# Embedding lookups, pairwise feature dot products and a three-layer scoring network

A Trainium2 kernel in raw Bass, and a series of changes to it. Each change is traced through the code, then its result is given.

The kernel works through the batch in groups of 256 samples. Ten small tables are looked up on Tensor by multiplying table rows, split into `table_high` and `table_low`, with one-hot `match` tiles that Vector builds from `look_ids`; the other sixteen are gathered by GpSimd into `rows` and transposed by `turn`. Scalar moves both results and the dense features into `turned`, Tensor forms the pairwise products in `gram`, and Sync writes them to `scratch` and reads them back skewed into `pairs` (GpSimd reads the last group's last chunk) for `layer1`, `layer2` and `layer3`. Every engine runs its own program in a hand-made order; counted semaphores such as `mid_out`, `looked`, `tables_split` and `match_ready` order the shared buffers. The three `raw` slots used for loading tables lie over `grams`, `pairs` and `hidden1`, and `w1_dense_second` lies over `hidden2`.

## The inputs

The reference program's inputs, by name, type and shape:

~~~text
r_dense_features: float32 [2048, 128]
ids: int32 [2048, 26]
tbl_0: float32 [12500, 128]
tbl_1: float32 [12500, 128]
tbl_2: float32 [1250, 128]
tbl_3: float32 [125000, 128]
tbl_4: float32 [12500, 128]
tbl_5: float32 [12500, 128]
tbl_6: float32 [1250, 128]
tbl_7: float32 [12500, 128]
tbl_8: float32 [1000, 128]
tbl_9: float32 [1000, 128]
tbl_10: float32 [1000, 128]
tbl_11: float32 [1000, 128]
tbl_12: float32 [12500, 128]
tbl_13: float32 [1250, 128]
tbl_14: float32 [12500, 128]
tbl_15: float32 [1000, 128]
tbl_16: float32 [1000, 128]
tbl_17: float32 [1000, 128]
tbl_18: float32 [1000, 128]
tbl_19: float32 [1000, 128]
tbl_20: float32 [12500, 128]
tbl_21: float32 [12500, 128]
tbl_22: float32 [1250, 128]
tbl_23: float32 [1000, 128]
tbl_24: float32 [1000, 128]
tbl_25: float32 [1000, 128]
W_top1: float32 [607, 512]
b_top1: float32 [512]
W_top2: float32 [512, 256]
b_top2: float32 [256]
W_top3: float32 [256, 1]
~~~

## The kernel

This version passes the check below.

~~~python
import numpy as np
import concourse.bass as bass
from concourse import mybir
from contextlib import ExitStack
P = 128
D = 128
TABLES = 26
FEATURES = TABLES + 1
LOOKED = [8, 9, 10, 11, 15, 16, 17, 18, 19, 23]
GATHERED = [k for k in range(TABLES) if k not in LOOKED]
ORDER = [0] + [1 + k for k in LOOKED] + [1 + k for k in GATHERED]
LOOKS = len(LOOKED)
LOOK_PAIRS = LOOKS // 2
ID_SLOTS = 5
AHEAD = 6
FIRST_GATHERED = 1 + LOOKS
PARTS = 8
UNIT_OF = 4
UNITS = len(GATHERED) // UNIT_OF
N = 256
TILES = N // P
TURNS = TILES * UNITS
ROW = 32
QUADS = P // ROW
IN_QUAD = N // QUADS
STEPS = 4
IN_STEP = IN_QUAD // STEPS
BLOCK = P // QUADS
RAWS = 3
SPREAD = 112
SHIFTS = (FEATURES - 1) // 2
CHUNK_I = 9
CHUNKS = FEATURES // CHUNK_I
CHUNK_ROWS = CHUNK_I * SHIFTS
WIDTH = FEATURES + SHIFTS
BANK = 512
H1 = 512
H2 = 256
L1 = H1 // P
L2 = H2 // P
def build(nc, dense_t, index_t, look_rows_t, tables, w1_dense, w1_pairs, b1, w2, b2, w3, y):
    fp32, fp32r, int32 = mybir.dt.float32, mybir.dt.float32r, mybir.dt.int32
    ALU = mybir.AluOpType
    ACT = mybir.ActivationFunctionType
    batch = dense_t.shape[1]
    groups = batch // N
    table_rows = tables[LOOKED[0]].shape[0] // PARTS
    assert batch % N == 0 and all(tables[k].shape[0] == table_rows * PARTS for k in LOOKED)
    assert SPREAD < table_rows <= P and LOOKS % 2 == 0 and len(GATHERED) % UNIT_OF == 0 and FEATURES <= ROW
    assert TURNS == 8 and STEPS == 4 and LOOKS == 10 and AHEAD == 6 and groups > 3
    ctx = ExitStack()
    with ctx:
        def sbuf(name, shape, dt=fp32):
            return ctx.enter_context(nc.sbuf_tensor(name, shape, dt))
        def psum(name, shape):
            return ctx.enter_context(nc.psum_tensor(name, shape, fp32))
        def sem(name):
            return ctx.enter_context(nc.semaphore(name))
        table_high = sbuf("table_high", [P, LOOKS, PARTS, D], fp32r)
        table_low = sbuf("table_low", [P, LOOKS, PARTS, D], fp32r)
        match = [sbuf(f"match{b}", [P, PARTS, N], fp32r) for b in range(2)]
        look_ids = [sbuf(f"look_ids{b}", [P, 2, N], int32) for b in range(ID_SLOTS)]
        row_number = sbuf("row_number", [P, PARTS], int32)
        turned = [sbuf(f"turned{b}", [D, N * FEATURES + ROW - FEATURES]) for b in range(2)]
        rows = [sbuf(f"rows{b}", [P, len(GATHERED), D]) for b in range(2)]
        index = sbuf("index", [P, groups * TILES, len(GATHERED)], int32)
        grams = sbuf("grams", [P, FEATURES, IN_QUAD])
        pairs = sbuf("pairs", [P, 2, CHUNKS, N])
        hidden1 = sbuf("hidden1", [P, L1, N])
        hidden2 = sbuf("hidden2", [P, L2, N])
        dense = sbuf("dense", [D, batch])
        w1_dense_sum = sbuf("w1_dense_sum", [D, H1])
        w1_pairs_sb = sbuf("w1_pairs_sb", [P, CHUNKS, H1])
        w2_sb = sbuf("w2_sb", [P, L1, H2])
        w3_sb = sbuf("w3_sb", [P, L2])
        b1_sb = sbuf("b1_sb", [P, L1])
        b2_sb = sbuf("b2_sb", [P, L2])
        identity = sbuf("identity", [P, P])
        y_row = sbuf("y_row", [1, 2, N])
        raw = [place.rearrange("p a b -> p (a b)")[0:table_rows, 0:PARTS * D]
               for place in (grams[:], pairs[:].rearrange("p h c n -> p (h c) n"), hidden1[:])]
        w1_dense_second = hidden2[:].rearrange("p a b -> p (a b)")
        by_sample = [turned[b][:, 0:N * FEATURES].rearrange("d (n f) -> d n f", f=FEATURES) for b in range(2)]
        scratch = nc.dram_tensor("scratch", (QUADS, ROW, WIDTH, IN_QUAD), fp32).ap()
        look_ps = [psum(f"look_ps{b}", [P, 2, N]) for b in range(2)]
        mid_ps = [psum(f"mid_ps{b}", [P, BANK]) for b in range(3)]
        layer_ps = [psum(f"layer_ps{b}", [P, 2, N]) for b in range(2)]
        row_number_ps = psum("row_number_ps", [P, PARTS])
        index_in = sem("index_in")
        look_ids_in = [sem(f"look_ids_in{b}") for b in range(ID_SLOTS)]
        raw_in = [sem(f"raw_in{b}") for b in range(RAWS)]
        dense_in = sem("dense_in")
        w1_dense_in = sem("w1_dense_in")
        weights_in = sem("weights_in")
        gathered = [[sem(f"gathered{b}_{u}") for u in range(UNITS)] for b in range(2)]
        zeroed = sem("zeroed")
        identity_made = sem("identity_made")
        row_numbers_made = sem("row_numbers_made")
        row_numbers_copied = sem("row_numbers_copied")
        pads_zeroed = sem("pads_zeroed")
        tables_high = sem("tables_high")
        tables_split = sem("tables_split")
        weights_summed = sem("weights_summed")
        match_ready = sem("match_ready")
        look_done = sem("look_done")
        looked = sem("looked")
        dense_put = sem("dense_put")
        turn_done = sem("turn_done")
        gram_done = sem("gram_done")
        mid_out = sem("mid_out")
        scratch_in = sem("scratch_in")
        pairs_in = sem("pairs_in")
        last_chunk_in = sem("last_chunk_in")
        layer1_done = sem("layer1_done")
        hidden1_ready = sem("hidden1_ready")
        layer2_done = sem("layer2_done")
        hidden2_ready = sem("hidden2_ready")
        layer3_done = sem("layer3_done")
        y_copied = sem("y_copied")
        y_stored = [sem(f"y_stored{b}") for b in range(2)]
        SCRATCH_DMAS = 2 * 16
        PAIRS_DMAS = CHUNKS * QUADS * 16
        WEIGHT_DMAS = 5 * 16
        def after(eng, sem, count):
            if count > 0:
                eng.wait_ge(sem, count)
        def look_number(g, r):
            if g == 0:
                return 2 * r if r < AHEAD else AHEAD + r
            if g == 1 and r < AHEAD:
                return 2 * r + 1
            return LOOKS * g + r
        def pair_number(g, q):
            if g == 0:
                return 2 * q if q < AHEAD // 2 else AHEAD // 2 + q
            if g == 1 and q < AHEAD // 2:
                return 2 * q + 1
            return LOOK_PAIRS * g + q
        def pair_end(number):
            if number < AHEAD:
                return look_number(number % 2, number // 2 * 2 + 1) + 1
            return 2 * number + 2
        PERIOD = TURNS + STEPS
        def turn_number(g, k):
            if g == 0:
                return k
            first = TURNS + PERIOD * (g - 1)
            if k >= STEPS and g + 1 == groups:
                return first + (10, 11, 12, 13)[k - STEPS]
            return first + (2 * k + 1 if k < STEPS else k + STEPS)
        def gram_number(g, k):
            first = TURNS + PERIOD * g
            if g + 1 == groups:
                return first - PERIOD + (8, 9, 14, 15)[k]
            return first + 2 * k
        block = ctx.enter_context(nc.Block())
        def load_pairs(eng, g, c, signal):
            for s in range(QUADS):
                first = s * ROW * WIDTH + c * CHUNK_I * (WIDTH + 1) + 1
                skewed = bass.AP(scratch.tensor, first * IN_QUAD,
                                 [[(WIDTH + 1) * IN_QUAD, CHUNK_I], [IN_QUAD, SHIFTS], [1, IN_QUAD]])
                eng.dma_start(pairs[0:CHUNK_ROWS, g % 2, c, s * IN_QUAD:(s + 1) * IN_QUAD], skewed).then_inc(signal, 16)
        @block.sync
        def _(sp):
            def load_look_ids(g, q):
                number = pair_number(g, q)
                b = number % ID_SLOTS
                if number >= ID_SLOTS:
                    sp.wait_ge(match_ready, pair_end(number - ID_SLOTS))
                sp.dma_start(look_ids[b][:].rearrange("p r n -> p (r n)"),
                             look_rows_t[number:number + 1, :].broadcast_to([P, 2 * N])).then_inc(look_ids_in[b], 16)
            def load_raw(r):
                b = r % RAWS
                rows_of = tables[LOOKED[r]].rearrange("(p c) d -> p (c d)", c=PARTS)
                after(sp, tables_split, r - RAWS + 1)
                sp.dma_start(raw[b][0:SPREAD], rows_of[0:SPREAD]).then_inc(raw_in[b], 16)
                sp.dma_start(raw[b][SPREAD:table_rows], rows_of[SPREAD:table_rows]).then_inc(raw_in[b], 16)
            def repack(g):
                sp.wait_ge(mid_out, gram_number(g, STEPS - 1) + 1)
                after(sp, pairs_in, PAIRS_DMAS * g)
                flat = scratch.rearrange("s i j x -> (s i) j x")
                sp.dma_start(flat[:, 0:FEATURES], grams[:]).then_inc(scratch_in, 16)
                sp.dma_start(flat[:, FEATURES:WIDTH], grams[:, 0:SHIFTS]).then_inc(scratch_in, 16)
                sp.wait_ge(scratch_in, SCRATCH_DMAS * (g + 1))
                after(sp, layer1_done, 2 * (g - 1))
                for c in range(CHUNKS if g + 1 < groups else CHUNKS - 1):
                    load_pairs(sp, g, c, pairs_in)
            def store_y(g):
                sp.wait_ge(y_copied, g + 1)
                sp.dma_start(y[:, g * N:(g + 1) * N], y_row[:, g % 2, :]).then_inc(y_stored[g % 2], 16)
            load_raw(0)
            load_look_ids(0, 0)
            load_look_ids(1, 0)
            load_raw(1)
            load_raw(2)
            load_look_ids(0, 1)
            load_look_ids(1, 1)
            load_look_ids(0, 2)
            load_raw(3)
            load_raw(4)
            load_look_ids(1, 2)
            load_look_ids(0, 3)
            load_raw(5)
            load_raw(6)
            load_look_ids(0, 4)
            load_raw(7)
            load_look_ids(1, 3)
            load_raw(8)
            load_look_ids(1, 4)
            load_raw(9)
            sp.dma_start(dense[:], dense_t).then_inc(dense_in, 16)
            sp.dma_start(w1_dense_sum[:], w1_dense[:, 0, :]).then_inc(w1_dense_in, 16)
            sp.dma_start(w1_dense_second, w1_dense[:, 1, :]).then_inc(w1_dense_in, 16)
            sp.dma_start(w1_pairs_sb[0:CHUNK_ROWS], w1_pairs).then_inc(weights_in, 16)
            sp.dma_start(b1_sb[:], b1).then_inc(weights_in, 16)
            sp.dma_start(w2_sb[:], w2).then_inc(weights_in, 16)
            sp.dma_start(b2_sb[:], b2).then_inc(weights_in, 16)
            sp.dma_start(w3_sb[:], w3).then_inc(weights_in, 16)
            for q in range(AHEAD // 2):
                load_look_ids(2, q)
            for g in range(1, groups):
                if g + 1 < groups:
                    load_look_ids(g + 1, 3)
                repack(g - 1)
                if g + 1 < groups:
                    load_look_ids(g + 1, 4)
                if g >= 2 and g + 1 < groups:
                    store_y(g - 2)
                if g + 2 < groups:
                    for q in range(AHEAD // 2):
                        load_look_ids(g + 2, q)
            repack(groups - 1)
            store_y(groups - 3)
            store_y(groups - 2)
            store_y(groups - 1)
            for b in range(2):
                sp.wait_ge(y_stored[b], 16 * (groups // 2))
        @block.gpsimd
        def _(pool):
            nc.gpsimd.iota(row_number[:], pattern=[[1, PARTS]], base=0,
                           channel_multiplier=PARTS).then_inc(row_numbers_made, 1)
            nc.gpsimd.memset(identity[:], 0.0).then_inc(zeroed, 1)
            pool.wait_ge(zeroed, 1)
            nc.gpsimd.affine_select(out=identity[:], in_=identity[:], compare_op=ALU.not_equal, fill=1.0,
                                    base=0, pattern=[[-1, P]], channel_multiplier=1).then_inc(identity_made, 1)
            pool.wait_ge(index_in, 16)
            for j in range(groups * TILES):
                for u in range(UNITS):
                    after(pool, turn_done, UNITS * (j - 2) + u + 1)
                    for n in range(UNIT_OF):
                        at = u * UNIT_OF + n
                        pool.indirect_dma_start(
                            out=rows[j % 2][:, at, :], out_offset=None, in_=tables[GATHERED[at]],
                            in_offset=bass.IndirectOffsetOnAxis(ap=index[:, j, at:at + 1], axis=0),
                        ).then_inc(gathered[j % 2][u], 16)
            pool.wait_ge(scratch_in, SCRATCH_DMAS * groups)
            pool.wait_ge(layer1_done, 2 * (groups - 2))
            load_pairs(pool, groups - 1, CHUNKS - 1, last_chunk_in)
        @block.tensor
        def _(pe):
            def look(g, r):
                number, pair = look_number(g, r), pair_number(g, r // 2)
                if g == 0:
                    pe.wait_ge(tables_split, r + 1)
                after(pe, looked, pair - 1)
                pe.wait_ge(match_ready, number + 1)
                for c in range(PARTS):
                    for part in (table_high, table_low):
                        last = nc.tensor.matmul(look_ps[pair % 2][:, r % 2, :], part[0:table_rows, r, c, :],
                                                match[number % 2][0:table_rows, c, :],
                                                start=(c == 0 and part is table_high),
                                                stop=(c == PARTS - 1 and part is table_low))
                last.then_inc(look_done, 1)
            def turn(g, k):
                j, u = g * TILES + k // UNITS, k % UNITS
                number = turn_number(g, k)
                after(pe, mid_out, number - 2)
                pe.wait_ge(gathered[j % 2][u], 16 * UNIT_OF * (j // 2 + 1))
                for n in range(UNIT_OF):
                    last = nc.tensor.transpose(mid_ps[number % 3][:, n * P:(n + 1) * P],
                                               rows[j % 2][:, u * UNIT_OF + n, :], identity[:])
                last.then_inc(turn_done, 1)
            def gram(g, k):
                number = gram_number(g, k)
                if k == 0:
                    pe.wait_ge(mid_out, turn_number(g, TURNS - 1 if g + 1 < groups else UNITS - 1) + 1)
                    pe.wait_ge(looked, pair_number(g, LOOK_PAIRS - 1) + 1)
                    pe.wait_ge(dense_put, g + 1)
                if k == STEPS // TILES and g + 1 == groups:
                    pe.wait_ge(mid_out, turn_number(g, TURNS - 1) + 1)
                after(pe, mid_out, number - 2)
                for i in range(IN_STEP):
                    for s in range(QUADS):
                        x = k * IN_STEP + i
                        n = (x // BLOCK * P + s * BLOCK + x % BLOCK) * FEATURES
                        last = nc.tensor.matmul(
                            mid_ps[number % 3][s * ROW:(s + 1) * ROW, i * FEATURES:(i + 1) * FEATURES],
                            turned[g % 2][:, n:n + ROW], turned[g % 2][:, n:n + FEATURES], start=True, stop=True)
                last.then_inc(gram_done, 1)
            def layer1(g, o):
                if o == 0 and g + 1 < groups:
                    pe.wait_ge(pairs_in, PAIRS_DMAS * (g + 1))
                if o == 0 and g + 1 == groups:
                    pe.wait_ge(pairs_in, PAIRS_DMAS * (g + 1) - QUADS * 16)
                    pe.wait_ge(last_chunk_in, QUADS * 16)
                if o == 2:
                    after(pe, y_copied, g)
                nc.tensor.matmul(layer_ps[o // 2][:, o % 2, :], w1_dense_sum[:, o * P:(o + 1) * P],
                                 dense[:, g * N:(g + 1) * N], start=True, stop=False)
                for c in range(CHUNKS):
                    last = nc.tensor.matmul(layer_ps[o // 2][:, o % 2, :], w1_pairs_sb[0:CHUNK_ROWS, c, o * P:(o + 1) * P],
                                            pairs[0:CHUNK_ROWS, g % 2, c, :], start=False, stop=(c == CHUNKS - 1))
                if o % 2 == 1:
                    last.then_inc(layer1_done, 1)
            def layer2(g):
                pe.wait_ge(hidden1_ready, L1 * (g + 1))
                for o in range(L2):
                    for c in range(L1):
                        last = nc.tensor.matmul(layer_ps[0][:, o, :], w2_sb[:, c, o * P:(o + 1) * P], hidden1[:, c, :],
                                                start=(c == 0), stop=(c == L1 - 1))
                last.then_inc(layer2_done, 1)
            def layer3(g):
                pe.wait_ge(hidden2_ready, L2 * (g + 1))
                for c in range(L2):
                    last = nc.tensor.matmul(layer_ps[1][0:1, 0, :], w3_sb[:, c:c + 1], hidden2[:, c, :],
                                            start=(c == 0), stop=(c == L2 - 1))
                last.then_inc(layer3_done, 1)
            pe.wait_ge(identity_made, 1)
            pe.wait_ge(pads_zeroed, 2)
            for r in range(AHEAD):
                look(0, r)
                look(1, r)
                if r > 0:
                    turn(0, r - 1)
            look(0, 6)
            turn(0, 5)
            look(0, 7)
            turn(0, 6)
            look(0, 8)
            turn(0, 7)
            look(0, 9)
            pe.wait_ge(dense_in, 16)
            for g in range(1, groups - 1):
                if g == 2:
                    pe.wait_ge(weights_summed, 1)
                    pe.wait_ge(weights_in, WEIGHT_DMAS)
                gram(g - 1, 0)
                turn(g, 0)
                look(g, 6)
                if g >= 2:
                    layer1(g - 2, 0)
                    layer1(g - 2, 1)
                gram(g - 1, 1)
                turn(g, 1)
                look(g, 7)
                if g >= 2:
                    layer1(g - 2, 2)
                    layer1(g - 2, 3)
                gram(g - 1, 2)
                turn(g, 2)
                look(g, 8)
                if g >= 2:
                    layer2(g - 2)
                gram(g - 1, 3)
                turn(g, 3)
                look(g, 9)
                if g >= 2:
                    layer3(g - 2)
                turn(g, 4)
                look(g + 1, 0)
                look(g + 1, 1)
                turn(g, 5)
                look(g + 1, 2)
                turn(g, 6)
                look(g + 1, 3)
                turn(g, 7)
                look(g + 1, 4)
                look(g + 1, 5)
            g = groups - 1
            for k in range(STEPS):
                gram(g - 1, k)
                turn(g, k)
                look(g, AHEAD + k)
            layer1(g - 2, 0)
            layer1(g - 2, 1)
            gram(g, 0)
            layer1(g - 2, 2)
            gram(g, 1)
            turn(g, 4)
            turn(g, 5)
            turn(g, 6)
            turn(g, 7)
            layer1(g - 2, 3)
            gram(g, 2)
            layer2(g - 2)
            gram(g, 3)
            layer3(g - 2)
            for g in (groups - 2, groups - 1):
                for o in range(L1):
                    layer1(g, o)
                layer2(g)
                layer3(g)
        @block.vector
        def _(dve):
            def matches(g, r):
                number, pair = look_number(g, r), pair_number(g, r // 2)
                b = pair % ID_SLOTS
                if r % 2 == 0:
                    dve.wait_ge(look_ids_in[b], 16 * (pair // ID_SLOTS + 1))
                after(dve, look_done, number - 1)
                shape = [table_rows, PARTS, N]
                nc.vector.tensor_tensor(
                    match[number % 2][0:table_rows],
                    look_ids[b][0:table_rows, r % 2].unsqueeze(1).broadcast_to(shape),
                    row_number_ps[0:table_rows].unsqueeze(2).broadcast_to(shape),
                    ALU.is_equal).then_inc(match_ready, 1)
            def split_low(r):
                dve.wait_ge(tables_high, r + 1)
                nc.vector.tensor_tensor(table_low[0:table_rows, r].rearrange("p c d -> p (c d)"), raw[r % RAWS],
                                        table_high[0:table_rows, r].bitcast(fp32).rearrange("p c d -> p (c d)"),
                                        ALU.subtract).then_inc(tables_split, 1)
            dve.wait_ge(row_numbers_made, 1)
            nc.vector.tensor_copy(row_number_ps[:], row_number[:]).then_inc(row_numbers_copied, 1)
            for b in range(2):
                nc.vector.memset(turned[b][:, N * FEATURES:], 0.0).then_inc(pads_zeroed, 1)
            dve.wait_ge(row_numbers_copied, 1)
            for r in range(LOOKS):
                matches(0, r)
                split_low(r)
                if r < AHEAD:
                    matches(1, r)
            dve.wait_ge(w1_dense_in, 2 * 16)
            nc.vector.tensor_tensor(w1_dense_sum[:], w1_dense_sum[:], w1_dense_second, ALU.add).then_inc(weights_summed, 1)
            for g in range(1, groups):
                for r in range(AHEAD if g == 1 else 0, LOOKS):
                    matches(g, r)
        @block.scalar
        def _(act):
            def split_high(r):
                act.wait_ge(raw_in[r % RAWS], 2 * 16 * (r // RAWS + 1))
                nc.scalar.copy(table_high[0:table_rows, r].rearrange("p c d -> p (c d)"),
                               raw[r % RAWS]).then_inc(tables_high, 1)
            def take_look(g, pair):
                number = pair_number(g, pair)
                act.wait_ge(look_done, pair_end(number))
                nc.scalar.copy(by_sample[g % 2][:, :, 1 + 2 * pair:3 + 2 * pair],
                               look_ps[number % 2][:].rearrange("d f n -> d n f")).then_inc(looked, 1)
            def take_turned(g, k):
                tile, u = k // UNITS, k % UNITS
                act.wait_ge(turn_done, TURNS * g + k + 1)
                first = FIRST_GATHERED + u * UNIT_OF
                nc.scalar.copy(by_sample[g % 2][:, tile * P:(tile + 1) * P, first:first + UNIT_OF],
                               mid_ps[turn_number(g, k) % 3][:].rearrange("d (f x) -> d x f", f=UNIT_OF)).then_inc(mid_out, 1)
            def put_dense(g):
                nc.scalar.copy(by_sample[g % 2][:, :, 0].rearrange("d (t s x) -> d s t x", t=TILES, s=QUADS),
                               dense[:, g * N:(g + 1) * N].rearrange("d (s t x) -> d s t x", t=TILES, s=QUADS)).then_inc(
                                   dense_put, 1)
            def take_gram(g, k):
                act.wait_ge(gram_done, STEPS * g + k + 1)
                if k == 0:
                    after(act, scratch_in, SCRATCH_DMAS * g)
                nc.scalar.copy(grams[:, :, k * IN_STEP:(k + 1) * IN_STEP],
                               mid_ps[gram_number(g, k) % 3][:, 0:IN_STEP * FEATURES].rearrange(
                                   "p (x j) -> p j x", j=FEATURES)).then_inc(mid_out, 1)
            def relu1(g, half):
                act.wait_ge(layer1_done, 2 * g + half + 1)
                for o in (2 * half, 2 * half + 1):
                    nc.scalar.activation(hidden1[:, o, :], layer_ps[half][:, o % 2, :], ACT.Relu,
                                         bias=b1_sb[:, o:o + 1]).then_inc(hidden1_ready, 1)
            def relu2(g):
                act.wait_ge(layer2_done, g + 1)
                for o in range(L2):
                    nc.scalar.activation(hidden2[:, o, :], layer_ps[0][:, o, :], ACT.Relu,
                                         bias=b2_sb[:, o:o + 1]).then_inc(hidden2_ready, 1)
            def copy_y(g):
                act.wait_ge(layer3_done, g + 1)
                after(act, y_stored[g % 2], 16 * (g // 2))
                nc.scalar.copy(y_row[:, g % 2, :], layer_ps[1][0:1, 0, :]).then_inc(y_copied, 1)
            nc.scalar.dma_start(index[:].rearrange("p a b -> p (a b)"), index_t).then_inc(index_in, 16)
            for r in range(RAWS):
                split_high(r)
            for r in range(AHEAD):
                if r % 2 == 1:
                    take_look(0, r // 2)
                    take_look(1, r // 2)
                split_high(r + RAWS)
                if r > 0:
                    take_turned(0, r - 1)
            split_high(9)
            take_turned(0, 5)
            take_look(0, 3)
            take_turned(0, 6)
            take_turned(0, 7)
            take_look(0, 4)
            act.wait_ge(dense_in, 16)
            put_dense(0)
            act.wait_ge(tables_split, LOOKS)
            act.wait_ge(weights_summed, 1)
            act.wait_ge(weights_in, WEIGHT_DMAS)
            for g in range(1, groups - 1):
                take_gram(g - 1, 0)
                take_turned(g, 0)
                if g >= 2:
                    relu1(g - 2, 0)
                take_gram(g - 1, 1)
                take_turned(g, 1)
                take_look(g, 3)
                if g >= 2:
                    relu1(g - 2, 1)
                take_gram(g - 1, 2)
                take_turned(g, 2)
                if g >= 2:
                    relu2(g - 2)
                take_gram(g - 1, 3)
                take_turned(g, 3)
                take_look(g, 4)
                if g >= 2:
                    copy_y(g - 2)
                take_turned(g, 4)
                take_look(g + 1, 0)
                take_turned(g, 5)
                put_dense(g)
                take_turned(g, 6)
                take_look(g + 1, 1)
                take_turned(g, 7)
                take_look(g + 1, 2)
            g = groups - 1
            take_gram(g - 1, 0)
            take_turned(g, 0)
            take_gram(g - 1, 1)
            take_turned(g, 1)
            take_look(g, 3)
            take_gram(g - 1, 2)
            take_turned(g, 2)
            put_dense(g)
            take_gram(g - 1, 3)
            take_turned(g, 3)
            take_look(g, 4)
            relu1(g - 2, 0)
            take_gram(g, 0)
            take_gram(g, 1)
            take_turned(g, 4)
            take_turned(g, 5)
            take_turned(g, 6)
            take_turned(g, 7)
            relu1(g - 2, 1)
            take_gram(g, 2)
            relu2(g - 2)
            take_gram(g, 3)
            copy_y(g - 2)
            for g in (groups - 2, groups - 1):
                for half in range(2):
                    relu1(g, half)
                relu2(g)
                copy_y(g)
def kernel(**inputs):
    import concourse.bacc as bacc
    from concourse.bass_utils import run_bass_kernel_spmd
    a = {name: np.ascontiguousarray(value) for name, value in inputs.items()}
    w1, w2, w3 = a["W_top1"], a["W_top2"], a["W_top3"]
    batch = a["ids"].shape[0]
    groups = batch // N
    n_pairs = FEATURES * (FEATURES - 1) // 2
    w1_dense = np.stack([w1[:D], w1[D + n_pairs:]], axis=1)
    row_of = {}
    for i in range(FEATURES):
        for j in range(i + 1, FEATURES):
            row_of[i, j] = D + len(row_of)
    order = []
    for i in range(FEATURES):
        for s in range(1, SHIFTS + 1):
            one, two = ORDER[i], ORDER[(i + s) % FEATURES]
            order.append(row_of[min(one, two), max(one, two)])
    w1_pairs = w1[order].reshape(CHUNKS, CHUNK_ROWS, H1).transpose(1, 0, 2)
    index = a["ids"][:, GATHERED].reshape(batch // P, P, len(GATHERED)).transpose(1, 0, 2).reshape(P, -1)
    look_rows = a["ids"][:, LOOKED].reshape(groups, N, LOOK_PAIRS, 2).transpose(0, 2, 3, 1)
    opening = look_rows[0:2, 0:AHEAD // 2].transpose(1, 0, 2, 3).reshape(-1, 2 * N)
    look_rows = np.concatenate([opening, look_rows[0, AHEAD // 2:].reshape(-1, 2 * N),
                                look_rows[1, AHEAD // 2:].reshape(-1, 2 * N), look_rows[2:].reshape(-1, 2 * N)])
    dense_t = a["r_dense_features"].reshape(groups, TILES, QUADS, BLOCK, D).transpose(4, 0, 2, 1, 3).reshape(D, batch)
    arrays = {
        "dense_t": dense_t, "index": index, "look_rows": look_rows,
        **{f"table{k}": a[f"tbl_{k}"] for k in range(TABLES)},
        "w1_dense": w1_dense, "w1_pairs": w1_pairs, "b1": a["b_top1"].reshape(L1, P).T,
        "w2": w2.reshape(L1, P, H2).transpose(1, 0, 2), "b2": a["b_top2"].reshape(L2, P).T,
        "w3": w3.reshape(L2, P).T,
    }
    arrays = {name: np.ascontiguousarray(v) for name, v in arrays.items()}
    nc = bacc.Bacc("TRN2", target_bir_lowering=False, num_devices=1, dynamic_dma_scratch_size=4096)
    ap = {name: nc.dram_tensor(f"in_{name}", v.shape, mybir.dt.from_np(v.dtype), kind="ExternalInput").ap()
          for name, v in arrays.items()}
    y = nc.dram_tensor("out_y", (1, batch), mybir.dt.float32, kind="ExternalOutput").ap()
    build(nc, ap["dense_t"], ap["index"], ap["look_rows"], [ap[f"table{k}"] for k in range(TABLES)],
          ap["w1_dense"], ap["w1_pairs"], ap["b1"], ap["w2"], ap["b2"], ap["w3"], y)
    result = run_bass_kernel_spmd(nc, [{f"in_{name}": v for name, v in arrays.items()}], core_ids=[0])
    out = result.results[0]["out_y"].reshape(groups, QUADS, TILES, BLOCK)
    return np.ascontiguousarray(out.transpose(0, 2, 1, 3)).reshape(batch, 1)
~~~

## The check

Each version is built for the chip and then run in the instruction-level simulator with its race detector on. The run must end, and the outputs must be finite and agree with the reference within bounds. A version can fail by a data race (a PSUM bank conflict among them), a semaphore race, a deadlock, NaN or inf, wrong values, a read of memory that it has not written, or a refusal by the build. The simulator fills memory that was never written with NaN and refuses most reads of bytes that still belong to an earlier tile.

## Change 1, to the kernel above

~~~diff
--- before.py
+++ after.py
@@ -495,9 +495,10 @@
             act.wait_ge(dense_in, 16)
             put_dense(0)
             act.wait_ge(tables_split, LOOKS)
-            act.wait_ge(weights_summed, 1)
-            act.wait_ge(weights_in, WEIGHT_DMAS)
             for g in range(1, groups - 1):
+                if g == 2:
+                    act.wait_ge(weights_summed, 1)
+                    act.wait_ge(weights_in, WEIGHT_DMAS)
                 take_gram(g - 1, 0)
                 take_turned(g, 0)
                 if g >= 2:
~~~

The change moves Scalar's waits on `weights_summed` and `weights_in` from before its main loop to the start of that loop's `g == 2` pass. Two things are to be checked: whether everything Scalar issues in the `g == 1` pass is independent of those two semaphores, and whether `relu1` and `relu2` still come after the bias loads and after Vector's read of `w1_dense_second` in `hidden2`.

In the `g == 1` pass Scalar issues `take_gram(0, 0)` to `take_gram(0, 3)`, `take_turned(1, 0)` to `take_turned(1, 7)`, five `take_look` calls and `put_dense(1)`. `relu1`, `relu2` and `copy_y` sit under `if g >= 2:`. The pass reads PSUM and `dense`, and writes `grams` and `by_sample`. `act.wait_ge(dense_in, 16)` covers `dense`, and `act.wait_ge(tables_split, LOOKS)` covers `grams`, which is also `raw[0]`; both stay ahead of the loop. Neither moved semaphore guards a byte of this pass.

`groups > 3` puts 2 inside `range(1, groups - 1)`, so both waits are issued, at the top of that pass. `relu1(0, 0)`, `relu2(0)` and all later calls follow them in Scalar's program. `weights_in` at 80 covers five loads of 16, `b1_sb` and `b2_sb` among them. `weights_summed` at 1 is raised by Vector's add, the reader of `hidden2`. That add precedes `matches(1, 6)`, and the five loads precede `repack(0)`, so both counts arrive without Scalar's `g == 2` pass.

Verdict: it passes the check.

Result: the version passed the check.

## Change 2, on top of change 1

~~~diff
--- before.py
+++ after.py
@@ -39,7 +39,7 @@
 L1 = H1 // P
 L2 = H2 // P
 def build(nc, dense_t, index_t, look_rows_t, tables, w1_dense, w1_pairs, b1, w2, b2, w3, y):
-    fp32, fp32r, int32 = mybir.dt.float32, mybir.dt.float32r, mybir.dt.int32
+    fp32, fp32r, int32, int16 = mybir.dt.float32, mybir.dt.float32r, mybir.dt.int32, mybir.dt.int16
     ALU = mybir.AluOpType
     ACT = mybir.ActivationFunctionType
     batch = dense_t.shape[1]
@@ -59,7 +59,7 @@
         table_high = sbuf("table_high", [P, LOOKS, PARTS, D], fp32r)
         table_low = sbuf("table_low", [P, LOOKS, PARTS, D], fp32r)
         match = [sbuf(f"match{b}", [P, PARTS, N], fp32r) for b in range(2)]
-        look_ids = [sbuf(f"look_ids{b}", [P, 2, N], int32) for b in range(ID_SLOTS)]
+        look_ids = [sbuf(f"look_ids{b}", [P, 2, N], int16) for b in range(ID_SLOTS)]
         row_number = sbuf("row_number", [P, PARTS], int32)
         turned = [sbuf(f"turned{b}", [D, N * FEATURES + ROW - FEATURES]) for b in range(2)]
         rows = [sbuf(f"rows{b}", [P, len(GATHERED), D]) for b in range(2)]
@@ -86,10 +86,12 @@
         mid_ps = [psum(f"mid_ps{b}", [P, BANK]) for b in range(3)]
         layer_ps = [psum(f"layer_ps{b}", [P, 2, N]) for b in range(2)]
         row_number_ps = psum("row_number_ps", [P, PARTS])
+        first_index_in = sem("first_index_in")
         index_in = sem("index_in")
         look_ids_in = [sem(f"look_ids_in{b}") for b in range(ID_SLOTS)]
         raw_in = [sem(f"raw_in{b}") for b in range(RAWS)]
         dense_in = sem("dense_in")
+        dense_rest_in = sem("dense_rest_in")
         w1_dense_in = sem("w1_dense_in")
         weights_in = sem("weights_in")
         gathered = [[sem(f"gathered{b}_{u}") for u in range(UNITS)] for b in range(2)]
@@ -208,16 +210,19 @@
             load_raw(8)
             load_look_ids(1, 4)
             load_raw(9)
-            sp.dma_start(dense[:], dense_t).then_inc(dense_in, 16)
+            sp.dma_start(dense[:, 0:N], dense_t[:, 0:N]).then_inc(dense_in, 16)
+            sp.wait_ge(gram_done, 1)
+            load_look_ids(2, 0)
+            sp.dma_start(dense[:, N:], dense_t[:, N:]).then_inc(dense_rest_in, 16)
+            load_look_ids(2, 1)
             sp.dma_start(w1_dense_sum[:], w1_dense[:, 0, :]).then_inc(w1_dense_in, 16)
             sp.dma_start(w1_dense_second, w1_dense[:, 1, :]).then_inc(w1_dense_in, 16)
+            load_look_ids(2, 2)
             sp.dma_start(w1_pairs_sb[0:CHUNK_ROWS], w1_pairs).then_inc(weights_in, 16)
             sp.dma_start(b1_sb[:], b1).then_inc(weights_in, 16)
             sp.dma_start(w2_sb[:], w2).then_inc(weights_in, 16)
             sp.dma_start(b2_sb[:], b2).then_inc(weights_in, 16)
             sp.dma_start(w3_sb[:], w3).then_inc(weights_in, 16)
-            for q in range(AHEAD // 2):
-                load_look_ids(2, q)
             for g in range(1, groups):
                 if g + 1 < groups:
                     load_look_ids(g + 1, 3)
@@ -243,8 +248,10 @@
             pool.wait_ge(zeroed, 1)
             nc.gpsimd.affine_select(out=identity[:], in_=identity[:], compare_op=ALU.not_equal, fill=1.0,
                                     base=0, pattern=[[-1, P]], channel_multiplier=1).then_inc(identity_made, 1)
-            pool.wait_ge(index_in, 16)
+            pool.wait_ge(first_index_in, 16)
             for j in range(groups * TILES):
+                if j == 1:
+                    pool.wait_ge(index_in, 16)
                 for u in range(UNITS):
                     after(pool, turn_done, UNITS * (j - 2) + u + 1)
                     for n in range(UNIT_OF):
@@ -342,6 +349,7 @@
             pe.wait_ge(dense_in, 16)
             for g in range(1, groups - 1):
                 if g == 2:
+                    pe.wait_ge(dense_rest_in, 16)
                     pe.wait_ge(weights_summed, 1)
                     pe.wait_ge(weights_in, WEIGHT_DMAS)
                 gram(g - 1, 0)
@@ -429,10 +437,12 @@
                 split_low(r)
                 if r < AHEAD:
                     matches(1, r)
+            for r in range(AHEAD, LOOKS):
+                matches(1, r)
             dve.wait_ge(w1_dense_in, 2 * 16)
             nc.vector.tensor_tensor(w1_dense_sum[:], w1_dense_sum[:], w1_dense_second, ALU.add).then_inc(weights_summed, 1)
-            for g in range(1, groups):
-                for r in range(AHEAD if g == 1 else 0, LOOKS):
+            for g in range(2, groups):
+                for r in range(LOOKS):
                     matches(g, r)
         @block.scalar
         def _(act):
@@ -476,7 +486,9 @@
                 act.wait_ge(layer3_done, g + 1)
                 after(act, y_stored[g % 2], 16 * (g // 2))
                 nc.scalar.copy(y_row[:, g % 2, :], layer_ps[1][0:1, 0, :]).then_inc(y_copied, 1)
-            nc.scalar.dma_start(index[:].rearrange("p a b -> p (a b)"), index_t).then_inc(index_in, 16)
+            nc.scalar.dma_start(index[:, 0], index_t[:, 0:len(GATHERED)]).then_inc(first_index_in, 16)
+            nc.scalar.dma_start(index[:, 1:].rearrange("p a b -> p (a b)"),
+                                index_t[:, len(GATHERED):]).then_inc(index_in, 16)
             for r in range(RAWS):
                 split_high(r)
             for r in range(AHEAD):
@@ -520,6 +532,8 @@
                 take_turned(g, 4)
                 take_look(g + 1, 0)
                 take_turned(g, 5)
+                if g == 1:
+                    act.wait_ge(dense_rest_in, 16)
                 put_dense(g)
                 take_turned(g, 6)
                 take_look(g + 1, 1)
@@ -574,7 +588,8 @@
             order.append(row_of[min(one, two), max(one, two)])
     w1_pairs = w1[order].reshape(CHUNKS, CHUNK_ROWS, H1).transpose(1, 0, 2)
     index = a["ids"][:, GATHERED].reshape(batch // P, P, len(GATHERED)).transpose(1, 0, 2).reshape(P, -1)
-    look_rows = a["ids"][:, LOOKED].reshape(groups, N, LOOK_PAIRS, 2).transpose(0, 2, 3, 1)
+    low_halves = np.ascontiguousarray(a["ids"]).view(np.int16).reshape(batch, TABLES, -1)[:, :, 0]
+    look_rows = low_halves[:, LOOKED].reshape(groups, N, LOOK_PAIRS, 2).transpose(0, 2, 3, 1)
     opening = look_rows[0:2, 0:AHEAD // 2].transpose(1, 0, 2, 3).reshape(-1, 2 * N)
     look_rows = np.concatenate([opening, look_rows[0, AHEAD // 2:].reshape(-1, 2 * N),
                                 look_rows[1, AHEAD // 2:].reshape(-1, 2 * N), look_rows[2:].reshape(-1, 2 * N)])
~~~

The change narrows `look_ids` to int16, splits the `index` and `dense` loads in two, and places later loads behind a Sync wait on `gram_done`. Two things are to be checked: whether `gram(0, 0)` can finish without any load queued behind `sp.wait_ge(gram_done, 1)`, and whether the low halves in `look_ids` compare with `row_number_ps` as the full ids did.

`gram(0, 0)` waits for `mid_out` at 8, `looked` at 8 and `dense_put` at 1. Its eight `turn` calls need gathers released by `first_index_in` and, from `j == 1`, by `index_in`; Scalar issues both loads first. Id pairs 0 to 9, all ten `load_raw` calls and `dense[:, 0:N]` are queued on Sync ahead of `sp.wait_ge(gram_done, 1)`. Vector reaches `matches(0, 9)` before its wait on `w1_dense_in`. So no load behind the wait feeds `gram(0, 0)`. The first reader of `dense[:, N:]` is `put_dense(1)`, which follows Scalar's wait on `dense_rest_in`.

`table_rows <= P` and `PARTS` of 8 bound a looked table at 1024 rows, so an id lies in 0 to 1023 and its low half is the whole id. `look_rows` and `look_ids` are both int16, so Sync's load casts nothing. `row_number_ps` holds `8 * p + c` in fp32. The Trainium skill's page "VectorE: DVE Perf Modes" says integer operands are converted to fp32, exactly below 2^24, so `ALU.is_equal` marks the same entries.

Verdict: it passes the check.

Result: the version passed the check.

## Change 3, on top of change 2

~~~diff
--- before.py
+++ after.py
@@ -84,7 +84,9 @@
         scratch = nc.dram_tensor("scratch", (QUADS, ROW, WIDTH, IN_QUAD), fp32).ap()
         look_ps = [psum(f"look_ps{b}", [P, 2, N]) for b in range(2)]
         mid_ps = [psum(f"mid_ps{b}", [P, BANK]) for b in range(3)]
-        layer_ps = [psum(f"layer_ps{b}", [P, 2, N]) for b in range(2)]
+        layer_banks = psum("layer_banks", [P, 2, 2, N])
+        layer_ps = [layer_banks[:, b] for b in range(2)]
+        raw_ps = layer_banks[:].rearrange("p b h n -> p (b h n)")[0:table_rows]
         row_number_ps = psum("row_number_ps", [P, PARTS])
         first_index_in = sem("first_index_in")
         index_in = sem("index_in")
@@ -101,6 +103,7 @@
         row_numbers_copied = sem("row_numbers_copied")
         pads_zeroed = sem("pads_zeroed")
         tables_high = sem("tables_high")
+        raw_copied = sem("raw_copied")
         tables_split = sem("tables_split")
         weights_summed = sem("weights_summed")
         match_ready = sem("match_ready")
@@ -424,7 +427,8 @@
                     ALU.is_equal).then_inc(match_ready, 1)
             def split_low(r):
                 dve.wait_ge(tables_high, r + 1)
-                nc.vector.tensor_tensor(table_low[0:table_rows, r].rearrange("p c d -> p (c d)"), raw[r % RAWS],
+                dve.wait_ge(raw_copied, r + 1)
+                nc.vector.tensor_tensor(table_low[0:table_rows, r].rearrange("p c d -> p (c d)"), raw_ps,
                                         table_high[0:table_rows, r].bitcast(fp32).rearrange("p c d -> p (c d)"),
                                         ALU.subtract).then_inc(tables_split, 1)
             dve.wait_ge(row_numbers_made, 1)
@@ -450,6 +454,9 @@
                 act.wait_ge(raw_in[r % RAWS], 2 * 16 * (r // RAWS + 1))
                 nc.scalar.copy(table_high[0:table_rows, r].rearrange("p c d -> p (c d)"),
                                raw[r % RAWS]).then_inc(tables_high, 1)
+            def copy_raw(r):
+                after(act, tables_split, r)
+                nc.scalar.copy(raw_ps, raw[r % RAWS]).then_inc(raw_copied, 1)
             def take_look(g, pair):
                 number = pair_number(g, pair)
                 act.wait_ge(look_done, pair_end(number))
@@ -491,13 +498,18 @@
                                 index_t[:, len(GATHERED):]).then_inc(index_in, 16)
             for r in range(RAWS):
                 split_high(r)
+                if r == 0:
+                    copy_raw(0)
             for r in range(AHEAD):
+                copy_raw(r + 1)
                 if r % 2 == 1:
                     take_look(0, r // 2)
                     take_look(1, r // 2)
+                copy_raw(r + 1)
                 split_high(r + RAWS)
                 if r > 0:
                     take_turned(0, r - 1)
+            copy_raw(7)
             split_high(9)
             take_turned(0, 5)
             take_look(0, 3)
~~~

The change has Scalar copy each raw table into `raw_ps`, a view of the layer banks in PSUM, from which `split_low` now reads. Two things are to be checked: whether `raw_copied` at `r + 1` means that `raw_ps` holds table `r` until `split_low(r)` has read it, and whether the `copy_raw` calls as placed cover all ten tables.

`copy_raw(0)` raises `raw_copied` to 1. In pass `r = 0` of the `AHEAD` loop no `take_look` runs, so `copy_raw(r + 1)` is issued twice in a row, both times copying `raw[1]`, held in `pairs`, over all of `raw_ps`. Both wait for `tables_split` at 1, which `split_low(0)` raised after reading table 0. That count orders each copy after `copy_raw(0)`; no semaphore orders the second after the first. The Trainium skill's page "VectorE: DVE Perf Modes" reports a ScalarE accumulator output read stale by the next op without a semaphore, so issue order alone does not show that the earlier op has completed. Two writes of `layer_banks` race.

These two copies carry equal bytes, but the count is wrong as well: the second copy brings `raw_copied` to 3, and `split_low(2)` may then read table 1.

The calls give 1 + 12 + 1 = 14 increments but cover only tables 0 to 7, so `split_low(8)` and `split_low(9)` would read another table's rows. The double write of table 1 comes before either.

Verdict: it fails with a data race.

Result: the version failed with a data race.

~~~text
RaceCondition: Single-core race (core 0)
WRITE(layer_banks) without proper synchronization with prior op WRITE(layer_banks) which is Activation instruction #7, but this WRITE is only synchronized with Activation instructions through #4.
Prior Instruction I-5588 : ACT TensorCopy wait:S[tables_split]>=1 out=[dt.float32@layer_banks_set:[[1024, 125], [1, 1024]]] in=[dt.float32@pairs_set:[[1536, 125], [1, 1024]]]  update:S[raw_copied]++1
Current Instruction I-5590 : ACT TensorCopy wait:S[tables_split]>=1 out=[dt.float32@layer_banks_set:[[1024, 125], [1, 1024]]] in=[dt.float32@pairs_set:[[1536, 125], [1, 1024]]]  update:S[raw_copied]++1
~~~

## Change 4, on top of change 2

~~~diff
--- before.py
+++ after.py
@@ -84,7 +84,9 @@
         scratch = nc.dram_tensor("scratch", (QUADS, ROW, WIDTH, IN_QUAD), fp32).ap()
         look_ps = [psum(f"look_ps{b}", [P, 2, N]) for b in range(2)]
         mid_ps = [psum(f"mid_ps{b}", [P, BANK]) for b in range(3)]
-        layer_ps = [psum(f"layer_ps{b}", [P, 2, N]) for b in range(2)]
+        layer_banks = psum("layer_banks", [P, 2, 2, N])
+        layer_ps = [layer_banks[:, b] for b in range(2)]
+        raw_ps = layer_banks[:].rearrange("p b h n -> p (b h n)")[0:table_rows]
         row_number_ps = psum("row_number_ps", [P, PARTS])
         first_index_in = sem("first_index_in")
         index_in = sem("index_in")
@@ -101,6 +103,7 @@
         row_numbers_copied = sem("row_numbers_copied")
         pads_zeroed = sem("pads_zeroed")
         tables_high = sem("tables_high")
+        raw_copied = sem("raw_copied")
         tables_split = sem("tables_split")
         weights_summed = sem("weights_summed")
         match_ready = sem("match_ready")
@@ -424,7 +427,8 @@
                     ALU.is_equal).then_inc(match_ready, 1)
             def split_low(r):
                 dve.wait_ge(tables_high, r + 1)
-                nc.vector.tensor_tensor(table_low[0:table_rows, r].rearrange("p c d -> p (c d)"), raw[r % RAWS],
+                dve.wait_ge(raw_copied, r + 1)
+                nc.vector.tensor_tensor(table_low[0:table_rows, r].rearrange("p c d -> p (c d)"), raw_ps,
                                         table_high[0:table_rows, r].bitcast(fp32).rearrange("p c d -> p (c d)"),
                                         ALU.subtract).then_inc(tables_split, 1)
             dve.wait_ge(row_numbers_made, 1)
@@ -450,6 +454,9 @@
                 act.wait_ge(raw_in[r % RAWS], 2 * 16 * (r // RAWS + 1))
                 nc.scalar.copy(table_high[0:table_rows, r].rearrange("p c d -> p (c d)"),
                                raw[r % RAWS]).then_inc(tables_high, 1)
+            def copy_raw(r):
+                after(act, tables_split, r)
+                nc.scalar.copy(raw_ps, raw[r % RAWS]).then_inc(raw_copied, 1)
             def take_look(g, pair):
                 number = pair_number(g, pair)
                 act.wait_ge(look_done, pair_end(number))
@@ -491,17 +498,23 @@
                                 index_t[:, len(GATHERED):]).then_inc(index_in, 16)
             for r in range(RAWS):
                 split_high(r)
+                if r == 0:
+                    copy_raw(0)
             for r in range(AHEAD):
                 if r % 2 == 1:
                     take_look(0, r // 2)
                     take_look(1, r // 2)
+                copy_raw(r + 1)
                 split_high(r + RAWS)
                 if r > 0:
                     take_turned(0, r - 1)
+            copy_raw(7)
             split_high(9)
             take_turned(0, 5)
+            copy_raw(8)
             take_look(0, 3)
             take_turned(0, 6)
+            copy_raw(9)
             take_turned(0, 7)
             take_look(0, 4)
             act.wait_ge(dense_in, 16)
~~~

The change has Scalar copy each raw table into `raw_ps`, a view of the layer banks, for `split_low`, with `copy_raw(r + 1)` placed after the `take_look` calls. Two things are to be checked: whether each `take_look` can clear on only the tables copied ahead of it, and whether the last read of `raw_ps` precedes the first `layer1` write to `layer_banks`.

In passes 1, 3 and 5, `copy_raw(0)` to `copy_raw(r)` stand ahead of the two `take_look` calls, which wait for `look(0, r)` and `look(1, r)`. `look(0, r)` needs `tables_split` at `r + 1`; `split_low(r)` raises it from `tables_high` and `raw_copied` at `r + 1`, both already issued. For `r = 5` that is six copies, and `look(1, 5)` needs `looked` at 4, which passes 1 and 3 gave. `take_look(0, 3)` needs `look(0, 7)`, so `tables_split` at 8, with `copy_raw(7)` ahead. `take_look(0, 4)` needs `look(0, 9)`, so 10, with `copy_raw(9)` ahead. Each clears.

`split_low(9)` reads `raw_ps` last and raises `tables_split` to 10, having waited for `raw_copied` at 10. Tensor's opening `look(0, 9)` waits for `tables_split` at 10, and `layer1(0, 0)` is issued later, in the `g == 2` pass. So the first matmul into `layer_banks` follows both the last copy and the last read. The PSUM tensors use 2 + 3 + 2 + 1 = 8 banks.

Verdict: it passes the check.

Result: the version passed the check.
